# A change to a kernel

A Trainium2 kernel in raw Bass. Each change is traced through the code before it is run; then its result is given, and at the end why.

## The inputs

From the reference program:

~~~python
kernel_name = 'mk_decoder_preln_d4_seqx_r8_7ec63b'
~~~

The reference program's inputs, by name, type and shape:

~~~text
x: float32 [1, 1024, 128]
ctx_1024: float32 [1, 6404, 128]
mask_BxS2_bf1: bool [1, 6404]
mask_Bx1x1xS2_ik0: int32 [1, 1, 1, 6404]
L0_attn_W_Q: float32 [128, 128]
L0_attn_W_K: float32 [128, 128]
L0_attn_W_V: float32 [128, 128]
L0_attn_W_O: float32 [128, 128]
L0_xattn_Wq: float32 [128, 1024]
L0_xattn_bq: float32 [1024]
L0_xattn_Wk: float32 [128, 1024]
L0_xattn_bk: float32 [1024]
L0_xattn_Wv: float32 [128, 1024]
L0_xattn_bv: float32 [1024]
L0_xattn_Wo: float32 [1024, 128]
L0_xattn_bo: float32 [128]
L0_ffn_w1_w: float32 [512, 128]
L0_ffn_w1_s: float32 [512]
L0_ffn_w2_w: float32 [512, 128]
L0_ffn_w2_s: float32 [512]
L0_ffn_h1_w: float32 [512, 512]
L0_ffn_h1_s: float32 [512]
L0_ffn_h2_w: float32 [512, 512]
L0_ffn_h2_s: float32 [512]
L0_ffn_w3_w: float32 [128, 512]
L0_ffn_w3_s: float32 [128]
L1_attn_Wq: float32 [128, 1024]
L1_attn_bq: float32 [1024]
L1_attn_Wk: float32 [128, 1024]
L1_attn_bk: float32 [1024]
L1_attn_Wv: float32 [128, 1024]
L1_attn_bv: float32 [1024]
L1_attn_Wo: float32 [1024, 128]
L1_attn_bo: float32 [128]
L1_xattn_Wq: float32 [128, 128]
L1_xattn_Wkv: float32 [128, 256]
L1_ffn_W1: float32 [512, 128]
L1_ffn_b1: float32 [512]
L1_ffn_W2: float32 [128, 512]
L1_ffn_b2: float32 [128]
L2_attn_W_in: float32 [192, 128]
L2_attn_W_gate: float32 [192, 128]
L2_attn_conv_w: float32 [192, 1, 4]
L2_attn_conv_b: float32 [192]
L2_attn_W_out: float32 [128, 192]
L2_attn_rg_in_w: float32 [192, 192]
L2_attn_rg_in_b: float32 [192]
L2_attn_rg_gate_w: float32 [192, 192]
L2_attn_rg_gate_b: float32 [192]
L2_attn_forget_lambda: float32 [192]
L2_attn_mlp_gate_w: float32 [192, 128]
L2_attn_mlp_up_w: float32 [192, 128]
L2_attn_mlp_down_w: float32 [128, 192]
L2_attn_norm1_w: float32 [128]
L2_attn_norm2_w: float32 [128]
L2_xattn_Wq: float32 [128, 128]
L2_xattn_Wk: float32 [128, 128]
L2_xattn_Wv: float32 [128, 128]
L2_xattn_Wo: float32 [128, 128]
L2_ffn_sim_matrix: float32 [128, 16]
L2_ffn_gates: float32 [16]
L2_ffn_q_proj: float32 [16, 128, 128]
L2_ffn_k_proj: float32 [16, 128, 128]
L2_ffn_v_proj: float32 [16, 128, 128]
L2_ffn_o_proj: float32 [16, 128, 128]
L3_attn_W_Q: float32 [8, 16, 16]
L3_attn_W_K: float32 [8, 16, 16]
L3_attn_W_V: float32 [8, 16, 16]
L3_attn_W_G: float32 [128, 128]
L3_attn_W_O: float32 [128, 128]
L3_attn_gn_weight: float32 [128]
L3_attn_gn_bias: float32 [128]
L3_xattn_Wq: float32 [128, 128]
L3_xattn_bq: float32 [128]
L3_xattn_Wk: float32 [128, 128]
L3_xattn_bk: float32 [128]
L3_xattn_Wv: float32 [128, 128]
L3_xattn_bv: float32 [128]
L3_xattn_Wo: float32 [128, 128]
L3_xattn_bo: float32 [128]
L3_ffn_gate: float32 [128, 8]
L3_ffn_experts_w1: float32 [8, 128, 512]
L3_ffn_experts_w2: float32 [8, 512, 128]
L3_ffn_experts_w3: float32 [8, 128, 512]
~~~

## The kernel

This version passes the check below. Parts that the changes do not touch are left out, as marked.

~~~python
from contextlib import ExitStack
import math
import numpy as np
import concourse.bass as bass
from concourse import mybir
F32 = mybir.dt.float32
BF16 = mybir.dt.bfloat16
I32 = mybir.dt.int32
U32 = mybir.dt.uint32
ALU = mybir.AluOpType
ACT = mybir.ActivationFunctionType
AX = mybir.AxisListType.X
D = 128
S = 1024
HALF = 512
TOK_TILES = S // 128
CHUNK = 512
TPC = CHUNK // 128
# ... lines 19 to 21 left out
HALVES = [slice(h * HALF, (h + 1) * HALF) for h in range(S // HALF)]
class Signal:
    def __init__(self, sem):
        self.sem, self.n, self.base = sem, 0, 0
    def up(self):
        self.n += 1
        return self.sem, 1
    def dma(self):
        self.n += 16
        return self.sem, 16
    def at(self, k):
        assert k > 0
        return self.sem, self.base + k
    def dmas(self, k):
        assert k > 0
        return self.sem, self.base + 16 * k
    def all(self):
        return self.sem, self.n
class Kernel:
    def __init__(self, nc, ctx):
        self.nc, self.ctx, self.semaphores, self.idle, self.tiles = nc, ctx, {}, [], 0
        self.ps = ctx.enter_context(nc.psum_tensor("ps", [128, 8, HALF], F32))
    def named(self, name):
        if name not in self.semaphores:
            self.semaphores[name] = self.idle.pop(0) if self.idle else Signal(self.ctx.enter_context(self.nc.semaphore(f"{name}_{self.tiles}")))
        self.semaphores[name].base = self.semaphores[name].n
# ... lines 48 to 50 left out
    def keep(self, *names):
# ... lines 52 to 55 left out
    def tile(self, stack, name, shape, dt=F32):
        self.tiles += 1
        return stack.enter_context(self.nc.sbuf_tensor(f"{name}_{self.tiles}", list(shape), dt))
    def load(self, stack, arrived, name, src, shape=None, dt=F32):
        t = self.tile(stack, name, shape or src.shape, dt)
        self.nc.sync.dma_start(t[:], src).then_inc(*arrived.dma())
        return t
    def barrier(self, *landed):
        for sig in landed:
            self.nc.sync.wait_ge(*sig.all())
# ... lines 66 to 83 stand in the diff
                nc.scalar.wait_ge(*centered.at(h + 1))
# ... lines 85 to 93 stand in the diff
                nc.vector.wait_ge(*mean_done.at(h + 1))
# ... lines 95 to 106 stand in the diff
    return [normed.at(1), normed.at(2)]
def ffn_ternary_gated(k, io, X, stack):
    nc, ps = k.nc, k.ps
    F = io["L0_ffn_w1_w"].shape[1]
    T = F // 128
    arrived, gate_mm, gated, up_mm, upped, one_mm, first, two_mm, second, down_mm, x_added = k(
        "weights", "gate_mm", "gated", "up_mm", "upped", "one_mm", "first", "two_mm", "second", "down_mm", "x_added")
# ... lines 114 to 116 left out
    s1, s2, t1, t2, s3 = (flat("L0_ffn_" + n) for n in ("w1_s", "w2_s", "h1_s", "h2_s", "w3_s"))
    h1, h2, w3 = deep("L0_ffn_h1_w", F), deep("L0_ffn_h2_w", F), deep("L0_ffn_w3_w", D)
    h, tmp = k.tile(stack, "h", [D, S]), k.tile(stack, "tmp", [D, S])
    a, b = k.tile(stack, "a", [128, T, S]), k.tile(stack, "b", [128, T, S])
    normed = layer_norm(k, X, h, tmp)
    for e in (nc.tensor, nc.scalar, nc.vector):
        e.wait_ge(*arrived.all())
    def pe():
        for half, sl in enumerate(HALVES):
            nc.tensor.wait_ge(*normed[half])
# ... lines 127 to 136 left out
        for half, sl in enumerate(HALVES):
# ... lines 138 to 142 left out
        for half, sl in enumerate(HALVES):
# ... lines 144 to 148 left out
        for half, sl in enumerate(HALVES):
# ... lines 150 to 154 left out
        for half, sl in enumerate(HALVES):
# ... lines 156 to 158 left out
        for half, sl in enumerate(HALVES):
# ... lines 160 to 162 left out
        for half, sl in enumerate(HALVES):
# ... lines 164 to 167 left out
        for half, sl in enumerate(HALVES):
# ... lines 169 to 172 left out
        for half, sl in enumerate(HALVES):
# ... lines 174 to 179 left out
    nc, ps = k.nc, k.ps
# ... lines 181 to 204 left out
def ffn_ternary_gelu(k, io, X, stack):
    nc, ps = k.nc, k.ps
# ... lines 207 to 213 left out
    h, tmp = k.tile(stack, "h", [D, S]), k.tile(stack, "tmp", [D, S])
    work, a = k.tile(stack, "work", [128, 2, F]), k.tile(stack, "a", [128, T, S])
    s = k.tile(stack, "scales", [128, 2, 4])
    normed = layer_norm(k, X, h, tmp)
    nc.scalar.wait_ge(*arrived.all())
    first = ternary(k, arrived.all(), w1[:], work[:, 0, :], s[:, 0, :], 4, "w1")
# ... lines 220 to 223 left out
        for half, sl in enumerate(HALVES):
# ... lines 225 to 227 left out
        for half, sl in enumerate(HALVES):
# ... lines 229 to 233 left out
        for half, sl in enumerate(HALVES):
# ... lines 235 to 238 left out
        for half, sl in enumerate(HALVES):
# ... lines 240 to 244 left out
def recurrent_block(k, io, X, stack):
    nc, ps = k.nc, k.ps
    R, T = io["L2_attn_W_in"].shape[1] // 2, 2
    K = io["L2_attn_conv_w"].shape[-1]
# ... lines 249 to 260 left out
    x, h, tmp = (k.tile(stack, n, [D, S]) for n in ("x", "h", "tmp"))
    u_pad = k.tile(stack, "u_pad", [R, T, K - 1 + S])
    gate, u, ig, rg, t1 = (k.tile(stack, n, [R, T, S]) for n in ("gate", "u", "ig", "rg", "t1"))
# ... lines 264 to 280 left out
    centered = layer_norm(k, X, x, tmp)
    normed = layer_norm(k, x, h, tmp, center=False, weight=n1[:, 0:1], after=centered)
    def gates_pe():
        for half, sl in enumerate(HALVES):
# ... lines 285 to 287 left out
        for half, sl in enumerate(HALVES):
# ... lines 289 to 291 left out
        for half, sl in enumerate(HALVES):
# ... lines 293 to 298 left out
        for half, sl in enumerate(HALVES):
# ... lines 300 to 304 left out
        for half, sl in enumerate(HALVES):
# ... lines 306 to 308 left out
        for half, sl in enumerate(HALVES):
# ... lines 310 to 312 left out
        for half, sl in enumerate(HALVES):
# ... lines 314 to 316 left out
        for half, sl in enumerate(HALVES):
# ... lines 318 to 354 left out
        for half, sl in enumerate(HALVES):
# ... lines 356 to 359 left out
        for half, sl in enumerate(HALVES):
# ... lines 361 to 364 left out
    normed = layer_norm(k, x, h, tmp, center=False, weight=n2[:, 0:1], after=[x_mixed.at(1), x_mixed.at(2)])
    mlp_mm, mlp_gated, up_mm, upped, down_mm, x_down, x_added = k("gate_mm", "gated", "up_mm", "upped", "down_mm", "x_mixed", "x_added")
    def mlp_pe():
        for half, sl in enumerate(HALVES):
# ... lines 369 to 371 left out
        for half, sl in enumerate(HALVES):
            for m in range(T):
                nc.tensor.matmul(ps[0:R, 2 * half + m, :], lhsT=m_up[:, m * R:(m + 1) * R], rhs=h[:, sl], start=True, stop=True).then_inc(*up_mm.up())
        for half, sl in enumerate(HALVES):
# ... lines 376 to 380 left out
        for half, sl in enumerate(HALVES):
# ... lines 382 to 385 left out
        for half, sl in enumerate(HALVES):
# ... lines 387 to 390 left out
        for half, sl in enumerate(HALVES):
            nc.vector.wait_ge(*down_mm.at(half + 1))
            nc.vector.tensor_tensor(x[:, sl], x[:, sl], ps[:, 4 + 2 * half, :], ALU.add).then_inc(*x_down.up())
        for half, sl in enumerate(HALVES):
# ... lines 395 to 400 left out
    nc, ps = k.nc, k.ps
# ... lines 402 to 409 left out
        for h, sl in enumerate(HALVES):
# ... lines 411 to 423 left out
def spread_rows(k, rows, sel, n, dst, after):
    nc, ps = k.nc, k.ps
    spread_mm, spread = k("spread_mm", "spread")
# ... lines 427 to 444 left out
def ffn_experts(k, io, X, stack):
    nc, ps = k.nc, k.ps
    E, F = io["L3_ffn_experts_w1"].shape[0], io["L3_ffn_experts_w1"].shape[2]
# ... lines 448 to 455 left out
    h, tmp, acc = (k.tile(stack, n, [D, S]) for n in ("h", "tmp", "acc"))
    a = k.tile(stack, "a", [128, T, S])
    logits, w, hot = (k.tile(stack, n, [128, TOK_TILES, E]) for n in ("logits", "w", "hot"))
    top, both = k.tile(stack, "top", [128, TOK_TILES, 8]), k.tile(stack, "both", [128, TOK_TILES, 2])
# ... lines 460 to 474 left out
    normed = layer_norm(k, X, h, tmp)
# ... lines 476 to 515 left out
    spread = spread_rows(k, wT, sel, E, wB, [turned[0], turned[1], selected])
# ... lines 517 to 566 left out
        for half, sl in enumerate(HALVES):
# ... lines 568 to 573 left out
    nc, ps = k.nc, k.ps
# ... lines 575 to 596 left out
def cosformer(k, io, X, stack):
    nc, ps = k.nc, k.ps
# ... lines 599 to 605 left out
    bq, bk, bo = (k.load(stack, arrived, n, io["L1_attn_" + n]) for n in ("bq", "bk", "bo"))
    bv = k.load(stack, arrived, "bv", io["L1_attn_bv_row"].to_broadcast([128, P * 128]), [128, P * 128])
    wo = k.load(stack, arrived, "wo", io["L1_attn_Wo"].rearrange("(k p) n -> p k n", p=128), [128, P, D])
    h, tmp = k.tile(stack, "h", [D, S]), k.tile(stack, "tmp", [D, S])
    one_row, table = k.tile(stack, "one_row", [128, 128]), k.tile(stack, "table", [128, S])
    Q, K = k.tile(stack, "Q", [128, 2, S]), k.tile(stack, "K", [128, 2, S])
# ... lines 612 to 614 left out
    ones, spread = k.tile(stack, "ones", [128, 32]), k.tile(stack, "spread", [128, 2, 128])
# ... lines 616 to 638 left out
        for half, sl in enumerate(HALVES):
# ... lines 640 to 646 left out
    normed = layer_norm(k, X, h, tmp)
# ... lines 648 to 841 left out
    nc, ps = k.nc, k.ps
    H, d = 8, 16
    (arrived, made, sets_ready, qk_mm, rotating, q_set, k_set, value_mm, value_set, swish_mm, swished, scored, taken_dve, taken_act, weighed, zeroed,
     out_copied, means_mm, centered, squares, squares_mm, rooted, inverted, normal, out_mm, x_added) = k(
# ... lines 846 to 851 left out
    h, tmp = k.tile(stack, "h", [D, S]), k.tile(stack, "tmp", [D, S])
# ... lines 853 to 877 left out
    normed = layer_norm(k, X, h, tmp)
# ... lines 879 to 881 left out
        for half, sl in enumerate(HALVES):
# ... lines 883 to 890 left out
        for half, sl in enumerate(HALVES):
# ... lines 892 to 894 left out
        for half, sl in enumerate(HALVES):
# ... lines 896 to 915 left out
        for half, sl in enumerate(HALVES):
# ... lines 917 to 976 left out
        for half, sl in enumerate(HALVES):
# ... lines 978 to 1032 left out
        for half, sl in enumerate(HALVES):
# ... lines 1034 to 1040 left out
    nc, ps = k.nc, k.ps
# ... lines 1042 to 1145 left out
        rows, first = k.tile(stack, "set_rows", [128, 4, 4]), k.tile(stack, "set_first", [128, 4, 4])
        block = k.tile(stack, "set_block", [128, 4, 32])
        self.mine, self.at, self.but = (k.tile(stack, n, [128, 4]) for n in ("mine", "at", "but"))
        self.pick, self.spread = k.tile(stack, "pick", [128, 4, 128]), k.tile(stack, "spread", [128, 4, 4, 32])
# ... lines 1150 to 1162 left out
        self.k, self.rows, self.first, self.block, self.made, self.reduced = k, rows, first, block, made, reduced
    def finish(self):
        k, rows, first, block, made, reduced = self.k, self.rows, self.first, self.block, self.made, self.reduced
# ... lines 1166 to 1176 left out
    nc, ps = k.nc, k.ps
# ... lines 1178 to 1180 left out
    maxima_mm, shaded, reduced, negated, turned, rows_set, scored, exp_done, selected, weighed, out_copied, zeroed = k(
        "maxima_mm", "shaded", "reduced", "negated", "turned", "rows_set", "scored", "exp_done", "selected", "weighed", "out_copied", "zeroed")
    sums_mm, inverted, heads_mm, scaled, out_mm, x_added = k("sums_mm", "sums_inverted", "heads_mm", "scaled", "out_mm", "x_added")
# ... lines 1184 to 1189 left out
    h, tmp = k.tile(stack, "h", [D, S]), k.tile(stack, "tmp", [D, S])
# ... lines 1191 to 1200 left out
    normed = layer_norm(k, X, h, tmp)
    sets.finish()
    raw = {"q": tmp, "k": rotated_k}
# ... lines 1204 to 1239 left out
        for half, sl in enumerate(HALVES):
# ... lines 1241 to 1246 left out
        for half, sl in enumerate(HALVES):
# ... lines 1248 to 1262 left out
        for half, sl in enumerate(HALVES):
# ... lines 1264 to 1328 left out
        spread = sets.spread[:].rearrange("p g a r -> p g (a r)")
# ... lines 1330 to 1410 left out
        for half, sl in enumerate(HALVES):
# ... lines 1412 to 1418 left out
        for half, sl in enumerate(HALVES):
# ... lines 1420 to 1426 left out
def attention_of_experts(k, io, X, stack):
    nc, ps = k.nc, k.ps
    E = io["L2_ffn_sim_matrix"].shape[1]
# ... lines 1430 to 1438 left out
    h, tmp = k.tile(stack, "h", [D, S]), k.tile(stack, "tmp", [D, S])
    wB = k.tile(stack, "wB", [128, E, S])
    xe = k.tile(stack, "xe", [128, 2, S])
    Q, K, Vt = (k.tile(stack, n, [128, 1, S]) for n in ("Q", "K", "Vt"))
# ... lines 1443 to 1463 left out
    normed = layer_norm(k, X, h, tmp)
# ... lines 1465 to 1542 left out
    spread = spread_rows(k, wT, sel, E, wB, [back[0], back[1], selected])
# ... lines 1544 to 1567 left out
        for n, dst in enumerate((Q, K, Vt)):
# ... lines 1569 to 1602 left out
        for half, sl in enumerate(HALVES):
# ... lines 1604 to 1608 left out
def cross_1(k, io, X, stack):
    nc, ps, ctx = k.nc, k.ps, k.context
    scale = 1.0 / math.sqrt(D)
    (arrived, zeroed, turned_mm, turned, query_mm, query_out, absorbed_mm, query_set, query16_set, keys16_set, value_mm, value_set, maxima_mm, reduced, least,
     parts_step, rows_mm, rows_set, scored, exp_done, summed, weighed, sums_mm, sums_inverted, scaled, x_added) = k(
# ... lines 1614 to 1616 left out
    h, tmp = k.tile(stack, "h", [D, S]), k.tile(stack, "tmp", [D, S])
    wkT = k.tile(stack, "wkT", [128, 128])
    q, Q, Q16 = k.tile(stack, "q", [D, S]), k.tile(stack, "Q", [D, S]), k.tile(stack, "Q16", [D, S], BF16)
# ... lines 1620 to 1647 left out
    normed = layer_norm(k, X, h, tmp)
# ... lines 1649 to 1651 left out
        for half, sl in enumerate(HALVES):
# ... lines 1653 to 1655 left out
        for half, sl in enumerate(HALVES):
# ... lines 1657 to 1661 left out
        for half, sl in enumerate(HALVES):
            nc.scalar.wait_ge(*query_mm.at(half + 1))
            nc.scalar.copy(q[:, sl], ps[:, 4 + half, :]).then_inc(*query_out.up())
        for half, sl in enumerate(HALVES):
# ... lines 1666 to 1668 left out
        for half, sl in enumerate(HALVES):
# ... lines 1670 to 1778 left out
    def pool():
        done = 0
        for n in range(2 * U):
# ... lines 1782 to 1785 left out
            into, src = Ps[0:r, half, 0:count, :], Pr[0:r, n % 4, 0:count, :]
# ... lines 1787 to 1811 left out
        for half, sl in enumerate(HALVES):
# ... lines 1813 to 1827 left out
        self.n_keys = io["ones_keys"].shape[0]
        self.padded = io["ctx_1024"].shape[1]
        self.chunks = self.padded // CHUNK
        self.tiles = -(-self.n_keys // 128)
        (self.arrived,) = k.keep("context_in")
        self.t = k.tile(stack, "ctx", [128, self.padded])
# ... lines 1834 to 1840 left out
class MaskedContext:
    def __init__(self, k, io, ctx):
        nc = k.nc
        self.k, self.ctx, self.stack, self.early = k, ctx, ExitStack(), ExitStack()
# ... lines 1845 to 1848 left out
        self.t, self.bias = k.tile(self.stack, "ctx_masked", [128, ctx.padded]), k.tile(self.stack, "key_bias", [128, tiles])
        self.mask, self.drop = (k.tile(self.early, name, [128, ctx.padded], mask.dtype) for name in ("mask", "mask_drop"))
        raw, by_tile = k.tile(self.early, "raw", [tiles, 128], mask.dtype), k.tile(self.early, "by_tile", [tiles, 128])
# ... lines 1852 to 1863 left out
    def count(self):
        k, nc, raw, by_tile, tiles = self.k, self.k.nc, self.raw, self.by_tile, self.n_tiles
# ... lines 1866 to 1887 left out
    def keep(self):
# ... lines 1889 to 1900 left out
    def mean(self):
# ... lines 1902 to 1932 left out
def cross_0(k, io, X, stack):
    nc, ps, ctx = k.nc, k.ps, k.context
    P, C, KT, d = 8, ctx.chunks, ctx.tiles, 64
    N, LAG = P * C, C + 1
# ... lines 1937 to 1945 left out
    bq, bk, bv, bo = (k.load(stack, weights, n, io["L0_xattn_" + n]) for n in ("bq", "bk", "bv", "bo"))
# ... lines 1947 to 1951 left out
    Q, Qb = k.tile(stack, "Q", [128, 3, S]), k.tile(stack, "Qb", [128, 2, S], BF16)
    Qa, ones = k.tile(stack, "Qa", [128, 2, S], BF16), k.tile(stack, "ones", [128, 128], BF16)
    by_act = (0, 2, 4, 5, 7)
    with ExitStack() as early:
        kept, moved = k.tile(early, "kept", [128, len(by_act), 2, CHUNK], BF16), k.tile(early, "moved", [128, 4, 2, CHUNK], BF16)
# ... lines 1957 to 1964 left out
    normed = layer_norm(k, X, h, Ur)
# ... lines 1966 to 1988 left out
    def pe():
# ... lines 1990 to 2078 left out
        for g, j, steps in turns():
            for s in range(steps):
# ... lines 2081 to 2083 left out
                last = [q for q in items[1:] if g >= LAG and maxima_bank(g, s, steps, q) == 0]
# ... lines 2085 to 2105 left out
    def act():
        def exponential(j, s, half):
# ... lines 2108 to 2116 left out
            nc.scalar.activation(Pr[:, t % 4, half].rearrange("p a n -> p (a n)"), ps[:, 2 * half:2 * half + 2, :].rearrange("p a n -> p (a n)"), ACT.Exp,
                                 bias=key_bias[:, kt:kt + 1]).then_inc(*exp_done.up())
# ... lines 2119 to 2242 left out
    def pool():
        for g, j, steps in turns():
            for s in range(steps):
                if 0 <= j < N:
                    t = KT * (j // C) + TPC * (j % C) + s
                    into, src = Ps0[:, j // C % 2], Pr[:, t % 4, 0]
# ... lines 2249 to 2256 left out
                    into, src = Ps1[:, j // C % 2], Pr[:, t % 4, 1]
# ... lines 2258 to 2262 left out
                    else:
                        nc.gpsimd.wait_ge(*summed1.at(t))
                        nc.gpsimd.tensor_tensor(into, into, src, ALU.add).then_inc(*summed1.up())
                p = pair_for(g, s, -1, 1)
                if p is not None:
# ... lines 2268 to 2270 left out
                    nc.gpsimd.tensor_copy(Qb[:, p % 2, :], Q[:, p % 3, :]).then_inc(*query_copied.up())
# ... lines 2272 to 2276 left out
class SmallCross:
    def __init__(self, k, io, stack, name, softmax, masked, w, bias, out):
        nc = k.nc
        self.k, self.io, self.name, self.softmax, self.masked, self.w, self.bias, self.out = k, io, name, softmax, masked, w, bias, out
        self.H, self.d, self.dv = 16, 8, 9 if softmax else 8
        self.rows = 52 if softmax else 48
        dram = lambda n, shape, dt: nc.dram_tensor(f"{name}_dram_{n}", shape, dt, kind="Internal").ap()
        self.K = dram("K", (len(TERMS), self.H, self.d, k.context.padded), BF16)
        self.Q = dram("Q", (len(TERMS), self.H, self.d, S), BF16)
        self.O = dram("O", (self.H, self.dv, S), F32)
# ... lines 2287 to 2302 stand in the diff
        for first, last, t0, t1 in A.term_rows():
            nc.sync.dma_start(Kp[64 * a + first:64 * a + last, p % 3, sl], A.K[t0:t1, 2 * p + a, :, sl]).then_inc(*key_in.dma())
        if A.softmax:
            nc.sync.dma_start(Kp[64 * a + 32:64 * a + 36, p % 3, sl], A.key_rows[:, sl]).then_inc(*key_in.dma())
# ... lines 2307 to 2314 stand in the diff
    bq, bk = (k.load(stack, weights, n, io[A.bias[x]]) for x, n in enumerate(("bq", "bk"))) if A.bias else (None, None)
    valid = k.load(stack, weights, "valid", io["valid_keys"]) if A.softmax else None
    h, tmp, Qf = (k.tile(stack, n, [D, S]) for n in ("h", "tmp", "Qf"))
    qparts, qrest = k.tile(stack, "qparts", [128, 3, S], BF16), k.tile(stack, "qrest", [128, S])
    parts = k.tile(stack, "parts", [128, 3, 3, CHUNK], BF16)
    Kf = k.tile(stack, "Kf", [128, 3, CHUNK]) if A.softmax else None
    rest, least = k.tile(stack, "rest", [128, 3, CHUNK]), k.tile(stack, "least", [128, 2, CHUNK])
    key_bank, value_bank = (lambda c: (6, 0)[c % 2]), (lambda c: (7, 1)[c % 2])
    if A.softmax:
# ... lines 2324 to 2331 stand in the diff
        for half, sl in enumerate(HALVES):
            nc.tensor.wait_ge(*normed[half])
            nc.tensor.matmul(ps[:, 4 + half, :], lhsT=wq[:], rhs=h[:, sl], start=True, stop=True).then_inc(*query_mm.up())
        nc.tensor.wait_ge(*ctx.arrived.all())
        for c in range(C):
            if c >= 2:
                nc.tensor.wait_ge(*(kept if A.softmax else first_rest).at(c - 1))
            nc.tensor.matmul(ps[:, key_bank(c), :], lhsT=wk[:], rhs=ctx.t[:, c * CHUNK:(c + 1) * CHUNK], start=True, stop=True).then_inc(*key_mm.up())
            if c >= 2:
                nc.tensor.wait_ge(*value_out.at(c - 1))
            for s in range(ctx.tiles_in(c)):
                at = c * CHUNK + s * 128
                mm = nc.tensor.matmul(ps[:, value_bank(c), s * 128:(s + 1) * 128], lhsT=ctx.t[:, at:at + 128], rhs=wv[:], start=True, stop=True)
            mm.then_inc(*value_mm.up())
    def act():
# ... lines 2347 to 2349 left out
        for c in range(C):
            n = ctx.tiles_in(c)
            nc.scalar.wait_ge(*(kept if A.softmax else key_mm).at(c + 1))
            if c >= 3:
                nc.scalar.wait_ge(*key_stored[c % 3].dmas(3 * (c // 3)))
            nc.scalar.copy(parts[:, c % 3, 0], Kf[:, c % 3] if A.softmax else ps[:, key_bank(c), :]).then_inc(*first_set.up())
            nc.scalar.wait_ge(*value_mm.at(c + 1))
            nc.scalar.copy(A.V[:, c * TPC:c * TPC + n, :, 0:8], ps[:, value_bank(c), 0:n * 128].rearrange("p (j h d) -> p j h d", h=A.H, d=8)).then_inc(*value_out.up())
# ... lines 2358 to 2360 left out
    def dve():
        def query_parts():
            nc.vector.wait_ge(*weights.all())
            for half, sl in enumerate(HALVES):
                nc.vector.wait_ge(*query_mm.at(half + 1))
                nc.vector.tensor_scalar(Qf[:, sl], ps[:, 4 + half, :], bq[:, 0:1] if A.bias else 0.0, 1.0 / math.sqrt(A.d), ALU.add, ALU.mult).then_inc(*query_out.up())
            nc.vector.wait_ge(*query_out.at(2))
            nc.vector.tensor_copy(qparts[:, 0], Qf[:]).then_inc(*query_split.up())
            nc.vector.wait_ge(*query_split.at(1))
            nc.vector.tensor_tensor(qrest[:], Qf[:], qparts[:, 0], ALU.subtract).then_inc(*query_split.up())
            nc.vector.wait_ge(*query_split.at(2))
            nc.vector.tensor_copy(qparts[:, 1], qrest[:]).then_inc(*query_split.up())
            nc.vector.wait_ge(*query_split.at(3))
# ... lines 2374 to 2407 stand in the diff
                nc.vector.wait_ge(*second_rest.at(c - 2))
                nc.vector.wait_ge(*second_set.at(c - 2))
            nc.vector.tensor_tensor(rest[:, c % 3], Kf[:, c % 3] if A.softmax else ps[:, key_bank(c), :], parts[:, c % 3, 0], ALU.subtract).then_inc(*first_rest.up())
        def third(c):
            nc.vector.wait_ge(*second_set.at(c + 1))
            if c >= 2:
                nc.vector.wait_ge(*third_set.at(c - 1))
# ... lines 2415 to 2426 stand in the diff
            if 1 <= c <= C:
                without_first(c - 1)
            if c >= 2:
                third(c - 2)
# ... lines 2431 to 2437 stand in the diff
        def store(c):
            for part, done in enumerate((first_set, second_set, third_set)):
                terms = [n for n, (_, p) in enumerate(TERMS) if p == part]
                nc.sync.wait_ge(*done.at(c + 1))
                nc.sync.dma_start(A.K[terms[0]:terms[-1] + 1, :, :, c * CHUNK:(c + 1) * CHUNK].rearrange("g h r n -> (h r) g n"),
                                  parts[:, c % 3, part, :].unsqueeze(1).to_broadcast([128, len(terms), CHUNK])).then_inc(*key_stored[c % 3].dma())
        def stored(c):
# ... lines 2445 to 2455 stand in the diff
            nc.sync.wait_ge(*query_split.at(2 * part + 1))
            for g, (p, _) in enumerate(TERMS):
                if p == part:
                    nc.sync.dma_start(A.Q[g].rearrange("h r n -> (h r) n"), qparts[:, p, :]).then_inc(*query_stored.dma())
        for c in range(C):
# ... lines 2461 to 2483 stand in the diff
    N, LAG = P * C, C + 1
    scored, exp_done, weighed, maxima_mm, reduced, merged, rows_step, rows_mm, rows_set, out_copied, out_stored0, out_stored1, zeroed = k(
        "scored", "exp_done", "weighed", "maxima_mm", "reduced", "merged", "rows_step", "rows_mm", "rows_set",
# ... lines 2487 to 2492 left out
    head = lambda a: slice(64 * a, 64 * a + A.rows)
    def turns():
        for g in range(N + LAG + 1):
            j = g - LAG
            yield g, j, (ctx.tiles_in(j % C) if 0 <= j < N else TPC)
# ... lines 2498 to 2503 left out
    def unit_number(i, u):
        return 8 * i + u if i < LAG else 8 * LAG + 11 * (i - LAG) + u
    def maxima_at(g, s, steps):
# ... lines 2507 to 2512 stand in the diff
            if p >= 3:
                nc.sync.wait_ge(*scored.at(2 * KT * (p - 2)))
            small_fetch(k, A, Kp, p, A.key_in[p % 3])
# ... lines 2516 to 2519 left out
    def store(p):
        nc.sync.wait_ge(*out_copied.at(p + 1))
        for half, sl in enumerate(HALVES):
            for a in range(2):
                at = 32 * (2 * half + a)
                nc.sync.dma_start(A.O[2 * p + a, :, sl], Oc[at:at + 9, p % 2, :]).then_inc(*out_stored[p % 2].dma())
    def pe():
# ... lines 2527 to 2531 left out
        def maxima(i, u):
            first, n, b = units(i)[u]
            p = i // C
# ... lines 2535 to 2541 stand in the diff
            for item in range(first, first + n):
                q, a = item // 2, item % 2
                mm = nc.tensor.matmul(ps[:, b + item - first, 0:keys], lhsT=Q[head(a), p, q * 128:(q + 1) * 128], rhs=Kp[head(a), p % 3, at:at + keys], start=True, stop=True)
            mm.then_inc(*maxima_mm.up())
        def scores(j, s, half):
            p, kt = j // C, TPC * (j % C) + s
            t = KT * p + kt
            if kt == 0 and half == 0:
                nc.tensor.wait_ge(*rows_set.at(2 * p + 2))
            take_banks(2 * half, exp_done.at(2 * t + half + 1))
            for a in range(2):
                mm = nc.tensor.matmul(ps[:, 2 * half + a, :], lhsT=Kp[head(a), p % 3, kt * 128:(kt + 1) * 128], rhs=Q[head(a), p, HALVES[half]], start=True, stop=True)
# ... lines 2554 to 2615 left out
    def dve():
        nc.vector.memset(zero_row[:], 0.0).then_inc(*zeroed.up())
        for g in range(N):
# ... lines 2619 to 2629 left out
            if g % C == C - 1:
# ... lines 2631 to 2638 left out
                nc.vector.tensor_tensor(mz[:, :, :, 1], neg[:], mz[:, :, :, 0], ALU.subtract).then_inc(*rows_step.up())
# ... lines 2640 to 2643 left out
    k.barrier(A.first_in0, A.first_in1, *A.key_in, *out_stored)
def small_sigmoid(k, A, Q, Kp, stack):
    nc, ps, ctx = k.nc, k.ps, k.context
    P, KT = 8, ctx.tiles
    T = P * KT
    first = lambda u: 7 * (u // 2) + 4 * (u % 2)
# ... lines 2650 to 2652 left out
        "scored", "sigmoid_done", "weighed", "out_copied", "out_stored0", "out_stored1", "zeroed")
    out_stored = (out_stored0, out_stored1)
    Pr = k.tile(stack, "Pr", [128, 21, HALF])
    Oc = k.tile(stack, "Oc", [128, 2, HALF])
# ... lines 2657 to 2662 stand in the diff
            if p >= 3:
                nc.sync.wait_ge(*scored.at(unit_of(4 * KT * (p - 2) - 1) + 1))
            small_fetch(k, A, Kp, p, A.key_in[p % 3])
            if p >= 3:
# ... lines 2667 to 2669 left out
    def store(p):
        nc.sync.wait_ge(*out_copied.at(p + 1))
        for half, sl in enumerate(HALVES):
            for a in range(2):
                at = 32 * (2 * half + a)
                nc.sync.dma_start(A.O[2 * p + a, :, sl], Oc[at:at + 8, p % 2, :]).then_inc(*out_stored[p % 2].dma())
    def pe():
        def scores(u):
            if u >= 2:
                nc.tensor.wait_ge(*sigmoid_done.at(u - 1))
            for i in range(first(u), min(first(u + 1), 4 * T)):
                t, half, a = i // 4, i // 2 % 2, i % 2
# ... lines 2682 to 2688 stand in the diff
        def products(t):
            p, kt = t // KT, t % KT
            if kt == 0:
                if p:
# ... lines 2693 to 2731 left out
def small_output(k, A, X, stack):
    nc, ps, io = k.nc, k.ps, A.io
    weights, heads_in, sums_in, sums_step, inverse_stored, over_in, scaled, out_mm, x_added = k(
# ... lines 2735 to 2780 left out
def cross_2(k, io, X, stack):
    A = SmallCross(k, io, stack, "L2", False, None, ("L2_xattn_Wq", "L2_xattn_Wk", "L2_xattn_Wv"), None, ("L2_xattn_Wo", None))
    Q, Kp = k.tile(stack, "Q", [128, 8, S], BF16), k.tile(stack, "Kp", [128, 3, k.context.padded], BF16)
# ... lines 2784 to 2788 left out
def cross_3(k, io, X, stack):
    A = SmallCross(k, io, stack, "L3", True, (io["mask_Bx1x1xS2_ik0"], -1e9), ("L3_xattn_Wq", "L3_xattn_Wk", "L3_xattn_Wv"),
                   ("L3_xattn_bq", "L3_xattn_bk", "L3_xattn_bv"), ("L3_xattn_Wo", "L3_xattn_bo"))
    Q, Kp = k.tile(stack, "Q", [128, 8, S], BF16), k.tile(stack, "Kp", [128, 3, k.context.padded], BF16)
    with ExitStack() as inner:
        small_prepare(k, A, X, Q, Kp, inner)
    with ExitStack() as inner:
        small_softmax(k, A, Q, Kp, inner)
    small_output(k, A, X, stack)
class Constants:
    def __init__(self, k, stack):
        nc = k.nc
        made, copied = k("made", "copied")
# ... lines 2802 to 2807 stand in the diff
        for t, value in ((self.mean, 1.0 / D), (self.eps, LN_EPS), (self.one_eps, 1.0 + 1e-6), (self.zero, 0.0),
                         (self.ones, 1.0), (self.ones_col, 1.0), (self.ones16, 1.0)):
            nc.vector.memset(t[:], value)
        nc.gpsimd.memset(self.ident[:], 0.0)
# ... lines 2812 to 2814 left out
        nc.gpsimd.affine_select(out=self.ident[:], in_=self.ident[:], compare_op=ALU.not_equal, fill=1.0, base=0,
                                pattern=[[-1, 128]], channel_multiplier=1).then_inc(*made.up())
        nc.gpsimd.affine_select(out=self.causal[:], in_=self.causal[:], compare_op=ALU.is_ge, fill=0.0, base=0,
# ... lines 2818 to 2821 left out
        nc.vector.tensor_copy(self.ident16[:], self.ident[:]).then_inc(*copied.up())
def build(nc, io, counts, layers):
    with ExitStack() as ctx:
        k = Kernel(nc, ctx)
        x_in, x_out = k("x_in", "x_out")
        X = k.load(ctx, x_in, "X", io["x"])
# ... lines 2828 to 2848 left out
def kernel(**inputs):
# ... lines 2850 to 2852 left out
    for name, a in inputs.items():
# ... lines 2854 to 2858 left out
        if name == "ctx_1024":
            n_keys = a.shape[1]
            padded = -(-n_keys // CHUNK) * CHUNK
# ... lines 2862 to 2887 left out
def block_diagonal(w):
    h, d, _ = w.shape
# ... lines 2890 to 2932 left out
~~~

## The check

Each version is built for the chip and then run in the instruction-level simulator with its race detector on. The run must end, and the outputs must be finite and agree with the reference within bounds. A version can fail by a data race, a semaphore race, a deadlock, NaN or inf, wrong values, a read of memory that it has not written, or a refusal by the build. The simulator fills memory that was never written with NaN and refuses most reads of bytes that still belong to an earlier tile.

## Change 1, to the kernel above

~~~diff
--- before.py
+++ after.py
@@ -66,18 +66,26 @@
         self.nc.all_engine_barrier()
 def layer_norm(k, src, dst, tmp, center=True, weight=None, after=None):
     nc, ps, C = k.nc, k.ps, k.consts
-    mean_done, centered, squared, var_done, rooted, inverted, normed = k(
-        "mean_done", "centered", "squared", "var_done", "rooted", "inverted", "normed")
+    mean_done, centered, squared, var_done, rooted, inverted, placed, spread_done, normed = k(
+        "mean_done", "centered", "squared", "var_done", "rooted", "inverted", "placed", "spread_done", "normed")
     base = dst if center else src
+    four = lambda h: slice(4 * h, 4 * h + 4)
+    by_tile = lambda a: a.rearrange("p (i n) -> p i n", n=128)
     def pe():
         if center:
             for h, sl in enumerate(HALVES):
                 if after:
                     nc.tensor.wait_ge(*after[h])
                 nc.tensor.matmul(ps[:, h, :], lhsT=C.mean[:], rhs=src[:, sl], start=True, stop=True).then_inc(*mean_done.up())
+        for h in range(2):
+            nc.tensor.wait_ge(*squared.at(h + 1))
+            for i in range(4):
+                at = HALF * h + 128 * i
+                mm = nc.tensor.matmul(ps[:, 2 + h, i:i + 1], lhsT=tmp[:, at:at + 128], rhs=C.mean[:, 0:1], start=True, stop=True)
+            mm.then_inc(*var_done.up())
         for h, sl in enumerate(HALVES):
-            nc.tensor.wait_ge(*squared.at(h + 1))
-            nc.tensor.matmul(ps[:, 2 + h, :], lhsT=C.mean[:], rhs=tmp[:, sl], start=True, stop=True).then_inc(*var_done.up())
+            nc.tensor.wait_ge(*placed.at(h + 1))
+            nc.tensor.matmul(ps[:, 2 + h, :], lhsT=C.mean[:], rhs=tmp[:, sl], start=True, stop=True).then_inc(*spread_done.up())
     def act():
         for h, sl in enumerate(HALVES):
             if center:
@@ -85,9 +93,9 @@
             elif after:
                 nc.scalar.wait_ge(*after[h])
             nc.scalar.activation(tmp[:, sl], base[:, sl], ACT.Square).then_inc(*squared.up())
-        for h, sl in enumerate(HALVES):
+        for h in range(2):
             nc.scalar.wait_ge(*var_done.at(h + 1))
-            nc.scalar.activation(tmp[:, sl], ps[:, 2 + h, :], ACT.Sqrt, bias=C.eps[:, 0:1]).then_inc(*rooted.up())
+            nc.scalar.activation(C.roots[:, four(h)], ps[:, 2 + h, 0:4], ACT.Sqrt, bias=C.eps[:, 0:1]).then_inc(*rooted.up())
     def dve():
         if center:
             for h, sl in enumerate(HALVES):
@@ -95,12 +103,16 @@
                 nc.vector.tensor_tensor(dst[:, sl], src[:, sl], ps[:, h, :], ALU.subtract).then_inc(*centered.up())
         for h, sl in enumerate(HALVES):
             nc.vector.wait_ge(*rooted.at(h + 1))
-            nc.vector.reciprocal(tmp[:, sl], tmp[:, sl]).then_inc(*inverted.up())
+            nc.vector.reciprocal(C.roots[:, four(h)], C.roots[:, four(h)]).then_inc(*inverted.up())
             nc.vector.wait_ge(*inverted.at(h + 1))
+            nc.vector.scalar_tensor_tensor(by_tile(tmp[:, sl]), C.ident[:].unsqueeze(1).to_broadcast([128, 4, 128]), float(D),
+                                           C.roots[:, four(h)].unsqueeze(2).to_broadcast([128, 4, 128]), ALU.mult, ALU.mult).then_inc(*placed.up())
+        for h, sl in enumerate(HALVES):
+            nc.vector.wait_ge(*spread_done.at(h + 1))
             if weight is None:
-                nc.vector.tensor_tensor(dst[:, sl], base[:, sl], tmp[:, sl], ALU.mult).then_inc(*normed.up())
+                nc.vector.tensor_tensor(dst[:, sl], base[:, sl], ps[:, 2 + h, :], ALU.mult).then_inc(*normed.up())
             else:
-                nc.vector.scalar_tensor_tensor(dst[:, sl], base[:, sl], weight, tmp[:, sl], ALU.mult, ALU.mult).then_inc(*normed.up())
+                nc.vector.scalar_tensor_tensor(dst[:, sl], base[:, sl], weight, ps[:, 2 + h, :], ALU.mult, ALU.mult).then_inc(*normed.up())
     pe()
     act()
     dve()
@@ -2287,16 +2299,27 @@
         if softmax:
             self.inverse = dram("inverse", (self.H, S), F32)
             self.key_rows = dram("key_rows", (4, k.context.padded), BF16)
+            self.keep = dram("keep", (k.context.padded,), BF16)
         self.V = k.tile(stack, "V", [128, k.context.tiles, self.H, self.dv])
-        self.query_in, self.first_in0, self.first_in1, *self.key_in = k(
-            *(name + "_" + n for n in ("query_in", "first_keys_in0", "first_keys_in1", "key_in0", "key_in1", "key_in2")))
-        self.per_fetch = 6 if softmax else 2
+        self.query_in0, self.query_in1, self.first_in0, self.first_in1, *self.key_in = k(
+            *(name + "_" + n for n in ("query_in0", "query_in1", "first_keys_in0", "first_keys_in1", "key_in0", "key_in1", "key_in2")))
+        self.per_fetch, self.per_query, self.early_chunks = (6, 4, 7) if softmax else (2, 2, 7)
     def term_rows(self):
         return ((0, 32, 0, 4), (36, 52, 4, 6)) if self.softmax else ((0, 48, 0, 6),)
     def fetched(self, p):
         if p == 0:
             return [self.first_in0.dmas(self.per_fetch), self.first_in1.dmas(self.per_fetch)]
         return [self.key_in[p % 3].dmas(self.per_fetch * (p // 3 + (1 if p % 3 else 0)))]
+    def queries_in(self, p):
+        return self.query_in1.dmas(7 * self.per_query) if p else self.query_in0.dmas(self.per_query)
+def small_queries(k, A, Q, p):
+    for a in range(2):
+        for first, last, t0, t1 in A.term_rows():
+            k.nc.sync.dma_start(Q[64 * a + first:64 * a + last, p, :], A.Q[t0:t1, 2 * p + a]).then_inc(*(A.query_in1 if p else A.query_in0).dma())
+def small_rest(k, A, Q, Kp):
+    small_fetch(k, A, Kp, 0, A.first_in1, A.early_chunks * CHUNK, k.context.chunks * CHUNK)
+    for p in range(1, 8):
+        small_queries(k, A, Q, p)
 def small_fetch(k, A, Kp, p, key_in, lo=0, hi=None):
     nc, sl = k.nc, slice(lo, hi or k.context.padded)
     for a in range(2):
@@ -2307,8 +2330,9 @@
 def small_prepare(k, A, X, Q, Kp, stack):
     nc, ps, ctx, io = k.nc, k.ps, k.context, A.io
     C, T = ctx.chunks, ctx.tiles
-    (weights, query_mm, query_out, query_split, query_stored, rows_set, mask_in, spread_in, mask_padded, mask_step, rows_stored, keep_set) = k(
-        "weights", "query_mm", "query_out", "query_split", "query_stored", "query_rows", "mask_in", "spread_in", "mask_padded", "mask_step", "rows_stored", "keep_set")
+    (weights, query_mm, query_out, query_split, query_stored, rows_set, mask_in, mask_padded, mask_step, rows_stored, keep_stored, keep_in0, keep_in1) = k(
+        "weights", "query_mm", "query_out", "query_split", "query_stored", "query_rows", "mask_in", "mask_padded", "mask_step", "rows_stored", "keep_stored", "keep_in0", "keep_in1")
+    early_keys = 4 * CHUNK
     key_mm, kept, first_set, first_rest, second_set, second_rest, third_set, value_mm, value_out, valid_set, *key_stored = k(
         "key_mm", "kept", "first_set", "first_rest", "second_set", "second_rest", "third_set", "value_mm", "value_out", "valid_set", "key_stored0", "key_stored1", "key_stored2")
     wq, wk, wv = (k.load(stack, weights, n, io[A.w[x]]) for x, n in enumerate(("wq", "wk", "wv")))
@@ -2324,8 +2348,8 @@
         src, fill = A.masked
         full, left = ctx.n_keys // CHUNK, ctx.n_keys % CHUNK
         m, t, raw = k.tile(stack, "mask", [C, CHUNK]), k.tile(stack, "mask_rest", [C, CHUNK]), k.tile(stack, "mask_raw", [C, CHUNK], src.dtype)
-        mask_parts = k.tile(stack, "mask_parts", [C, 3, CHUNK], BF16)
-        spread, keep = k.tile(stack, "mask_spread", [128, ctx.padded], src.dtype), k.tile(stack, "keep", [128, 2, CHUNK], BF16)
+        mask_parts = k.tile(stack, "mask_parts", [C, 4, CHUNK], BF16)
+        keep = k.tile(stack, "keep", [128, ctx.padded], BF16)
     normed = layer_norm(k, X, h, tmp)
     def pe():
         nc.tensor.wait_ge(*weights.all())
@@ -2374,34 +2398,13 @@
             nc.vector.tensor_tensor(Qf[:], qrest[:], qparts[:, 1], ALU.subtract).then_inc(*query_split.up())
             nc.vector.wait_ge(*query_split.at(4))
             nc.vector.tensor_copy(qparts[:, 2], Qf[:]).then_inc(*query_split.up())
-        def mask_rows():
-            for a in range(2):
-                nc.vector.memset(Q[64 * a + 32:64 * a + 36], 1.0).then_inc(*rows_set.up())
-            nc.vector.wait_ge(*rows_set.at(2))
-            for a in range(2):
-                nc.vector.memset(Q[64 * a + 32:64 * a + 34], 0.0).then_inc(*rows_set.up())
-            nc.vector.memset(mask_parts[:, 2, :], 1.0)
-            nc.vector.wait_ge(*mask_padded.at(1))
-            nc.vector.wait_ge(*mask_in.dmas(2))
-            nc.vector.tensor_copy(m[:], raw[:]).then_inc(*mask_step.up())
-            nc.vector.wait_ge(*mask_step.at(1))
-            nc.vector.tensor_scalar(m[:], m[:], 0.0, fill, ALU.is_equal, ALU.mult).then_inc(*mask_step.up())
-            nc.vector.wait_ge(*mask_step.at(2))
-            nc.vector.tensor_copy(mask_parts[:, 0, :], m[:]).then_inc(*mask_step.up())
-            nc.vector.wait_ge(*mask_step.at(3))
-            nc.vector.tensor_tensor(t[:], m[:], mask_parts[:, 0, :], ALU.subtract).then_inc(*mask_step.up())
-            nc.vector.wait_ge(*mask_step.at(4))
-            nc.vector.tensor_copy(mask_parts[:, 1, :], t[:]).then_inc(*mask_step.up())
         def key_kept(c):
             sl = slice(c * CHUNK, (c + 1) * CHUNK)
             nc.vector.wait_ge(*key_mm.at(c + 1))
-            if c >= 2:
-                nc.vector.wait_ge(*kept.at(c - 1))
-            nc.vector.tensor_scalar(keep[:, c % 2], spread[:, sl], 0.0, None, ALU.not_equal).then_inc(*keep_set.up())
             if c >= 3:
                 nc.vector.wait_ge(*first_rest.at(c - 2))
-            nc.vector.wait_ge(*keep_set.at(c + 1))
-            nc.vector.scalar_tensor_tensor(Kf[:, c % 3], ps[:, key_bank(c), :], bk[:, 0:1], keep[:, c % 2], ALU.add, ALU.mult).then_inc(*kept.up())
+            nc.vector.wait_ge(*(keep_in0 if c < 4 else keep_in1).dmas(1))
+            nc.vector.scalar_tensor_tensor(Kf[:, c % 3], ps[:, key_bank(c), :], bk[:, 0:1], keep[:, sl], ALU.add, ALU.mult).then_inc(*kept.up())
         def without_first(c):
             nc.vector.wait_ge(*first_set.at(c + 1))
             if c >= 3:
@@ -2415,12 +2418,7 @@
             nc.vector.tensor_tensor(least[:, c % 2], rest[:, c % 3], parts[:, c % 3, 1], ALU.subtract).then_inc(*second_rest.up())
             nc.vector.wait_ge(*second_rest.at(c + 1))
             nc.vector.tensor_copy(parts[:, c % 3, 2], least[:, c % 2]).then_inc(*third_set.up())
-        if A.softmax:
-            mask_rows()
         query_parts()
-        if A.softmax:
-            nc.vector.wait_ge(*spread_in.dmas(1))
-            nc.vector.wait_ge(*mask_padded.at(2))
         for c in range(C + 2):
             if A.softmax and c < C:
                 key_kept(c)
@@ -2431,7 +2429,24 @@
     def pool():
         if A.softmax:
             nc.gpsimd.memset(raw[:], 0).then_inc(*mask_padded.up())
-            nc.gpsimd.memset(spread[:, ctx.n_keys:ctx.padded], 0).then_inc(*mask_padded.up())
+            nc.gpsimd.memset(mask_parts[:, 2, :], 1.0)
+            nc.gpsimd.wait_ge(*mask_in.dmas(2))
+            nc.gpsimd.tensor_copy(m[:], raw[:]).then_inc(*mask_step.up())
+            nc.gpsimd.wait_ge(*mask_step.at(1))
+            nc.gpsimd.tensor_scalar(m[:], m[:], 0.0, fill, ALU.is_equal, ALU.mult).then_inc(*mask_step.up())
+            nc.gpsimd.wait_ge(*mask_step.at(2))
+            nc.gpsimd.tensor_scalar(mask_parts[:, 3, :], m[:], 0.0, 1.0, ALU.is_equal, ALU.mult).then_inc(*mask_step.up())
+            nc.gpsimd.tensor_copy(mask_parts[:, 0, :], m[:]).then_inc(*mask_step.up())
+            nc.gpsimd.wait_ge(*mask_step.at(4))
+            nc.gpsimd.tensor_tensor(t[:], m[:], mask_parts[:, 0, :], ALU.subtract).then_inc(*mask_step.up())
+            nc.gpsimd.wait_ge(*mask_step.at(5))
+            nc.gpsimd.tensor_copy(mask_parts[:, 1, :], t[:]).then_inc(*mask_step.up())
+            for a in range(2):
+                nc.gpsimd.memset(Q[64 * a + 32:64 * a + 36], 1.0).then_inc(*rows_set.up())
+            nc.gpsimd.wait_ge(*rows_set.at(2))
+            for a in range(2):
+                nc.gpsimd.memset(Q[64 * a + 32:64 * a + 34], 0.0).then_inc(*rows_set.up())
+            nc.gpsimd.wait_ge(*rows_set.at(4))
             nc.gpsimd.wait_ge(*weights.all())
             nc.gpsimd.tensor_copy(A.V[:, :, :, 8], valid[:, 0:T].unsqueeze(2).to_broadcast([128, T, A.H])).then_inc(*valid_set.up())
     def sp():
@@ -2445,11 +2460,15 @@
             for x in range(c - 2, c + 1):
                 nc.sync.wait_ge(*key_stored[x % 3].dmas(3 * (x // 3 + 1)))
         if A.softmax:
-            nc.sync.wait_ge(*mask_padded.at(2))
+            nc.sync.wait_ge(*mask_padded.at(1))
             nc.sync.dma_start(raw[0:full, :], src[0:full * CHUNK].rearrange("(c n) -> c n", n=CHUNK)).then_inc(*mask_in.dma())
             nc.sync.dma_start(raw[full:full + 1, 0:left], src[full * CHUNK:ctx.n_keys].unsqueeze(0)).then_inc(*mask_in.dma())
-            nc.sync.dma_start(spread[:, 0:ctx.n_keys], src.unsqueeze(0).to_broadcast([128, ctx.n_keys])).then_inc(*spread_in.dma())
-            nc.sync.wait_ge(*mask_step.at(5))
+            nc.sync.wait_ge(*mask_step.at(3))
+            nc.sync.dma_start(A.keep.rearrange("(c n) -> c n", n=CHUNK), mask_parts[:, 3, :]).then_inc(*keep_stored.dma())
+            nc.sync.wait_ge(*keep_stored.dmas(1))
+            nc.sync.dma_start(keep[:, 0:early_keys], A.keep[0:early_keys].unsqueeze(0).to_broadcast([128, early_keys])).then_inc(*keep_in0.dma())
+            nc.sync.dma_start(keep[:, early_keys:ctx.padded], A.keep[early_keys:ctx.padded].unsqueeze(0).to_broadcast([128, ctx.padded - early_keys])).then_inc(*keep_in1.dma())
+            nc.sync.wait_ge(*mask_step.at(6))
             for row, part in enumerate((2, 2, 0, 1)):
                 nc.sync.dma_start(A.key_rows[row].rearrange("(c n) -> c n", n=CHUNK), mask_parts[:, part, :]).then_inc(*rows_stored.dma())
         for part in range(3):
@@ -2461,23 +2480,18 @@
             store(c)
             if c == 2:
                 nc.sync.wait_ge(*query_stored.all())
-                for p in range(8):
-                    for a in range(2):
-                        for first, last, t0, t1 in A.term_rows():
-                            nc.sync.dma_start(Q[64 * a + first:64 * a + last, p, :], A.Q[t0:t1, 2 * p + a]).then_inc(*A.query_in.dma())
+                small_queries(k, A, Q, 0)
+            if c == A.early_chunks + 1:
                 if A.softmax:
                     nc.sync.wait_ge(*rows_stored.all())
-            if c == C - 2:
-                stored(C - 4)
-                small_fetch(k, A, Kp, 0, A.first_in0, 0, (C - 3) * CHUNK)
-        stored(C - 1)
-        small_fetch(k, A, Kp, 0, A.first_in1, (C - 3) * CHUNK, C * CHUNK)
+                stored(A.early_chunks - 1)
+                small_fetch(k, A, Kp, 0, A.first_in0, 0, A.early_chunks * CHUNK)
     pe()
     act()
     dve()
     pool()
     sp()
-    k.barrier(weights, *([mask_in, spread_in, rows_stored] if A.softmax else []), query_stored, *key_stored, A.query_in)
+    k.barrier(weights, *([mask_in, rows_stored, keep_stored, keep_in0, keep_in1] if A.softmax else []), query_stored, *key_stored)
 def small_softmax(k, A, Q, Kp, stack):
     nc, ps, ctx = k.nc, k.ps, k.context
     P, C, KT = 8, ctx.chunks, ctx.tiles
@@ -2507,6 +2521,7 @@
         n = len(units(g)) if g < N else 0
         return range(n * s // steps, n * (s + 1) // steps)
     def sp():
+        small_rest(k, A, Q, Kp)
         for p in range(1, P):
             for mark in A.fetched(p - 1):
                 nc.sync.wait_ge(*mark)
@@ -2535,7 +2550,8 @@
             take_banks(b, reduced.at(unit_number(i, u) + 1))
             if i % C == 0 and u == 0:
                 nc.tensor.wait_ge(*A.fetched(p)[0])
-            if i == C - 3 and u == 0:
+                nc.tensor.wait_ge(*A.queries_in(p))
+            if i == A.early_chunks and u == 0:
                 nc.tensor.wait_ge(*A.fetched(0)[1])
             keys = ctx.keys_in(i % C)
             at = (i % C) * CHUNK
@@ -2657,6 +2673,7 @@
     zero_row = k.tile(stack, "zero_row", [1, HALF], BF16)
     head = lambda a: slice(64 * a, 64 * a + A.rows)
     def sp():
+        small_rest(k, A, Q, Kp)
         for p in range(1, P):
             for mark in A.fetched(p - 1):
                 nc.sync.wait_ge(*mark)
@@ -2682,7 +2699,8 @@
                 p, kt = t // KT, t % KT
                 if kt == 0 and i % 4 == 0:
                     nc.tensor.wait_ge(*A.fetched(p)[0])
-                if i == 4 * TPC * (ctx.chunks - 3):
+                    nc.tensor.wait_ge(*A.queries_in(p))
+                if i == 4 * TPC * A.early_chunks:
                     nc.tensor.wait_ge(*A.fetched(0)[1])
                 mm = nc.tensor.matmul(ps[:, i % 7, :], lhsT=Kp[head(a), p % 3, kt * 128:(kt + 1) * 128], rhs=Q[head(a), p, HALVES[half]], start=True, stop=True)
             mm.then_inc(*scored.up())
@@ -2802,6 +2820,7 @@
         self.mean, self.ident = k.tile(stack, "mean", [128, 128]), k.tile(stack, "ident", [128, 128])
         self.eps, self.one_eps = k.tile(stack, "eps", [128, 1]), k.tile(stack, "one_eps", [128, 1])
         self.zero = k.tile(stack, "zero", [1, HALF])
+        self.roots = k.tile(stack, "roots", [128, 8])
         self.ones, self.ones_col, self.ones16 = k.tile(stack, "ones", [1, 128]), k.tile(stack, "ones_col", [128, 1]), k.tile(stack, "ones16", [128, 16])
         self.ident16 = k.tile(stack, "ident16", [128, 128], BF16)
         self.causal, self.below = k.tile(stack, "causal", [128, 128]), k.tile(stack, "below", [128, 128])
~~~

### Trace

1. The hunks, in order.
 - `layer_norm` gains the signals `placed` and `spread_done`. The variance becomes four N=1 matmuls per half into columns 0:4 of bank 2+h. The root goes to `C.roots`, DVE builds diagonal blocks in `tmp`, and PE spreads them back into bank 2+h.
 - `SmallCross` gains the DRAM tensor `keep`, splits `query_in` into two signals, and sets `early_chunks` = 7.
 - `small_queries` and `small_rest` are new.
 - `small_prepare` moves the mask work to Pool, passes the keep row through DRAM, and delays the fetches of queries 1 to 7 and of the last keys.
 - The softmax and sigmoid kernels call `small_rest` and add waits.
 - `Constants` gains `roots` [128, 8].

2. Layer norm arithmetic. `lhsT=tmp[:, at:at+128]` with `rhs=C.mean[:, 0:1]` gives out[token] = sum over features of square / 128. That is one value per partition, so columns 0:4 hold four token tiles. `placed` writes ident × 128 × root reciprocal, with in0 and in1 both viewed as [128, 4, 128]. The second matmul with mean = 1/128 gives 128/128 × root of token n on every partition. The product has one nonzero term per output, so the value equals the old one up to rounding.

3. Layer norm order, for h=0 and h=1.
 - PE issues var 0 and var 1 after `squared` 1 and 2, then spread 0 and spread 1 after `placed` 1 and 2.
 - DVE does reciprocal 0, placed 0, reciprocal 1, placed 1, then normed 0 and 1.
 - Could it lock up? Placed 1 needs `rooted` 2, which needs var 1, and var 1 precedes every spread on PE. No cycle forms.
 - The four var matmuls carry one increment, on the last. The Trainium skill's TensorE page says matmuls complete in program order, so `var_done` covers all four.

4. Layer norm hazards.
 - Is `tmp` overwritten while PE still reads it as weights? Placed h follows `inverted`, `rooted` h+1 and `var_done` h+1, so those reads are over.
 - Does spread h write bank 2+h while ACT reads columns 0:4? `placed` h+1 follows `rooted` h+1.
 - While PE writes bank 3, ACT may read bank 2. These are different banks.
 - Reciprocal to placed on DVE has the wait `inverted.at(h + 1)`.

5. Operand legality. The final multiply has one PSUM input, `ps[:, 2 + h, :]`, and `base` in SBUF; the weighted form has a pointer scalar too. The skill's PSUM page allows one PSUM tensor input for VectorE. All PSUM outputs here are fp32 from PE. `roots` is written by ACT before its first read, and `ident` is written in `Constants`.

6. Later users of banks 2 and 3. DVE now reads them until normed, where ACT's Sqrt read them before. In `small_prepare` PE writes banks 4 and 5 for queries, then 6, 0, 7 and 1 for keys and values, so 2 and 3 stay untouched. In `mlp_pe` the up matmuls use `2 * half + m`: banks 0, 1 for half 0 and 2, 3 for half 1. Their opening waits are left out, as are the first PSUM writes of several other callers. The printed lines show no conflict.

7. Two norms in sequence, `recurrent_block`. The second norm waits on `after=centered`, whose entries are the first norm's `normed` marks. Square h then writes `tmp`; normed h already followed `spread_done` h+1, so PE has read that half. Var h writes bank 2+h after squared h+1, hence after DVE's read of that bank. `roots` is rewritten only after the new `var_done`, after DVE passed both placed steps. This closes on `nc.scalar.wait_ge(*after[h])`.

8. Mask work on Pool. The counts of `mask_step` are: copy 1, fill 2, keep 3, part 0 is 4, subtract 5, part 1 is 6. The Pool waits at 1, 2, 4 and 5 precede each dependent read, and SP waits 3 and 6. Instructions 3 and 4 only share a read of `m`. For a kept key `m` is 0 × -1e9 = -0.0, which equals 0, so keep = 1; masked and padded keys get 0, the padded ones because `raw` was zeroed. `raw` is read after `mask_in.dmas(2)`, and those DMAs follow `mask_padded.at(1)`. The memset of `mask_parts[:, 2]` comes before all six on the same queue, and Pool queues are strict FIFO; the skill warns about cores drifting between instructions, but each core performs its own share in order, so mark 6 comes after that memset.

9. The keep path. SP stores part 3 and waits `keep_stored.dmas(1)`, then loads bytes for chunks 0 to 3 and from chunk 4 on. `key_kept` waits `keep_in0` for c=0..3 and `keep_in1` from c=4, where sl starts at 2048 = `early_keys`. Each signal has one DMA, so the count of 16 is unambiguous. The removed `kept.at(c - 1)` guarded only the old two-slot keep buffer; `Kf` reuse still waits `first_rest.at(c - 2)`.

10. Removed DVE waits. `mask_rows` waited on padding and mask DMAs, and Pool now owns those. DVE no longer reads `spread`, so `spread_in` goes too. `bk` is covered by `weights.all()` in `query_parts`. Q rows 32:36 and 96:100 are written by Pool, while the query DMAs write rows 0:32 and 36:52 of each head. The ranges are disjoint, and the overlapping memsets have `rows_set.at(2)` between them.

11. The early fetch at c=8. `stored(6)` waits for chunks 4, 5 and 6: signals 1, 2, 0 at 6, 6 and 9 DMAs. Stores 7 and 8 are already issued on signals 1 and 2. Could their increments fill the count? ACT waits `key_stored[c % 3].dmas(3 * (c // 3))` before the first part of chunk 7, that is 6 DMAs, so chunk 4 has landed before store 7 can start; likewise 5 before 8. Signal 0 has no chunk 9 yet. This closes the semaphore-race question. The branch needs at least nine chunks; with 6404 keys and CHUNK = 512, C is 13.

12. The late fetches. The final `k.barrier` waits `query_stored` and `*key_stored`, replacing `stored(C - 1)`, so `small_rest` reads landed DRAM. `query_in0` receives 4 DMAs (softmax) or 2, and `query_in1` 28 or 14; `queries_in` waits those full totals. `first_in1` receives 6 or 2, matching `per_fetch`, and PE waits it at chunk 7. SP issues `small_rest` before its own wait on `fetched(0)`, so no wait lacks its source. Both query signals are fully consumed by PE before the closing barrier.

13. Space. `keep` in bf16 replaces a `spread` of equal length plus a 2 KiB buffer, and `mask_parts` grows by 1 KiB. `roots` adds 32 bytes. Growth is small.

14. Weighing. The riskiest new access is DVE's read of banks 2 and 3 in the final multiply, against later PE writes. For the printed callers it is closed by `nc.tensor.wait_ge(*normed[half])` and by the bank choice; unseen callers leave some doubt. The chunk count and the DMA counts agree with their waits. The forecast is a pass.

Verdict before the run: it passes the check (chance of passing: 78 in 100).

### Result

The version passed the check. It also gave the right result on a Trainium2 chip.

## Why change 1 passed

A near version failed with a data race:

~~~text
RaceCondition: Serialization hazard (Pool instruction with Q7 core 0 writing SBUF partitions 32-47 then Pool instruction with Q7 core 2 writing SBUF partitions 32-47): the earlier instruction is Pool instruction #1111 and engine Pool is only synchronized with Pool instructions through #1110 when the current instruction issues; two Q7 cores both reading, or both writing, the same 16 SBUF partitions at the same time can corrupt data and hang the Pool engine (seen on trn2 hardware). Make the Pool engine wait for the earlier instruction's completion before it issues the current one.
Earlier instruction:
[cut]
~~~

From that version to this one:

~~~diff
--- before.py
+++ after.py
@@ -2447,4 +2447,5 @@
             for a in range(2):
                 nc.gpsimd.memset(Q[64 * a + 32:64 * a + 34], 0.0).then_inc(*rows_set.up())
+            nc.gpsimd.wait_ge(*rows_set.at(4))
             nc.gpsimd.wait_ge(*weights.all())
             nc.gpsimd.tensor_copy(A.V[:, :, :, 8], valid[:, 0:T].unsqueeze(2).to_broadcast([128, T, A.H])).then_inc(*valid_set.up())
~~~

The new Pool sequence could most easily break where it ends. Change 1 moves the Q memsets from the vector engine to Pool, in front of `nc.gpsimd.tensor_copy(A.V[:, :, :, 8], ...)`.

Pool counts its Q7 cores from an operand's start partition. `Q[64 * a + 32:64 * a + 34]` with a=0 starts at 32, so core 0 writes in group 32-47. The copy spans 128 partitions from start 0, so core 2 writes that group. The tiles differ; the rule, which the message states, concerns two cores on the same 16 partitions.

In the passing version `nc.gpsimd.wait_ge(*rows_set.at(4))` holds the copy until all four memsets have completed. `rows_set.at(2)` covers only the first pair, and `weights.all()` counts loads.

The near version lacks only the `at(4)` wait. Its message gives core 0 then core 2 on 32-47. The memset with a=0 in the second pair is likely the earlier instruction: the first pair's a=0 memset had been waited for. The Trainium skill agrees that consecutive Pool instructions are no barrier between cores. Before the change these memsets ran on `nc.vector`, so Pool had no such pair with them.

The trace in hindsight. The deciding line was never examined: step 10 closes the Q memsets on `rows_set.at(2)`, which orders the two overlapping pairs, and passes over `rows_set.at(4)` and the copy into `A.V` behind it. Step 8 noted that cores drift between instructions, but applied this only to operands starting at partition 0. Step 14 named the reads of banks 2 and 3 as riskiest instead.

Steps 6 and 14 left doubt over unprinted callers; the passing check settles it for that check, and the chip run gave the right result. Recounted, step 11's 6, 6 and 9 DMAs hold, as do step 12's 4 or 2 and 28 or 14.

To carry over. When work moves to Pool, compare the start partitions of neighbouring Pool instructions: if different Q7 cores then write the same 16 partitions, even in different tiles, look for a wait on the earlier one's completion.
